# A change to a kernel

A Trainium2 kernel in Tile for eight cores. Each change is traced through the code before it is run; then its result is given, and at the end why.

## The inputs

From the reference program:

~~~python
kernel_name = 'mk_macaron_d2_jaxref_r4_25161d'
~~~

The reference program's inputs, by name, type and shape, before any split over the cores:

~~~text
L0_attn_x: bfloat16 [4, 512, 512]
L0_attn_qkv: bfloat16 [512, 1536]
L0_attn_o_proj: bfloat16 [512, 512]
L0_attn_gamma: bfloat16 [512]
L0_attn_beta: bfloat16 [512]
L0_ffn_W1: bfloat16 [2048, 512]
L0_ffn_W2: bfloat16 [512, 2048]
L0_ffn_W3: bfloat16 [2048, 512]
L1_attn_B: bfloat16 [256, 512]
L1_attn_C: bfloat16 [512, 256]
L1_attn_D: bfloat16 [512]
L1_ffn_gate_w: bfloat16 [1408, 512]
L1_ffn_up_w: bfloat16 [1408, 512]
L1_ffn_down_w: bfloat16 [512, 1408]
L1_ffn_gate_s: bfloat16 [1408]
L1_ffn_up_s: bfloat16 [1408]
L1_ffn_down_s: bfloat16 [512]
~~~

## The kernel

This version passes the check below.

~~~python
import numpy as np
import ml_dtypes
import concourse.bass as bass
from concourse import mybir
from concourse.masks import make_identity
from concourse.libnrt import PhysicalAddress, get_dma_mask_from_physical, logical_to_physical_core_id
from concourse.replica_groups import get_hbm_peer
BF = mybir.dt.bfloat16
F32 = mybir.dt.float32
ALU = mybir.AluOpType
ACT = mybir.ActivationFunctionType
AX = mybir.AxisListType
P = 128
D = 512
EPS = 1e-5
MASKED = -1e30
ALL = ("core_a", "core_b", "hbm")
GROUPS = [list(range(8))]
def input_shard_spec():
    return {
        "L0_attn_x": (("core_a", "core_b"), None, None),
        "L0_ffn_W1": (ALL, None),
        "L0_ffn_W2": (ALL, None),
        "L0_ffn_W3": (ALL, None),
        "L0_attn_o_proj": (None, "hbm"),
        "L1_attn_B": (ALL, None),
        "L1_attn_C": (ALL, None),
        "L1_ffn_gate_w": (ALL, None),
        "L1_ffn_up_w": (ALL, None),
        "L1_ffn_down_w": (ALL, None),
        "L1_ffn_gate_s": (ALL,),
        "L1_ffn_up_s": (ALL,),
        "L1_ffn_down_s": (ALL,),
    }
def _hadamard(n):
    h = np.ones((1, 1), np.float32)
    while h.shape[0] < n:
        h = np.block([[h, h], [h, -h]])
    return h
def _tables():
    had = _hadamard(P)
    had16 = np.kron(np.eye(8, dtype=np.float32), _hadamard(16))
    const = np.concatenate([had, had16], axis=1).astype(ml_dtypes.bfloat16)
    tri = np.where(np.arange(P)[None, :] <= np.arange(P)[:, None], 0.0, MASKED)
    zero = np.zeros((P, P))
    dead = np.full((P, P), MASKED)
    rows = []
    for h in range(2):
        rows.append(
            np.concatenate(
                [tri, zero if h else dead, zero, tri, zero, dead if h else zero], axis=1
            )
        )
    mask = np.concatenate(rows, axis=0).astype(ml_dtypes.bfloat16)
    return const, mask
def kernel(tc, ins, outs):
    nc = tc.nc
    out = outs[0]
    ins = {k: v[tuple(slice(None) for _ in v.shape)] for k, v in ins.items()}
    const_np, mask_np = _tables()
    const_d = nc.inline_tensor(const_np, name="k_const")
    mask_d = nc.inline_tensor(mask_np, name="k_mask")
    import contextlib
    with contextlib.ExitStack() as es:
        wp = es.enter_context(tc.sbuf_pool(name="wp", bufs=1))
        sp = es.enter_context(tc.sbuf_pool(name="sp", bufs=2))
        ps = es.enter_context(tc.psum_pool(name="ps", bufs=2))
        def psum(tag, shape, dt=F32):
            return ps.tile(shape, dt, name=f"ps_{tag}", tag=tag)
        es.enter_context(tc.manual_schedule())
        ident_t = wp.tile([P, P], BF, name="ident")
        make_identity(nc, ident_t[:])
        ident = ident_t[:]
        w1n = wp.tile([P, 2, D], BF, name="w1n", tag="w1n")
        w3n = wp.tile([P, 2, D], BF, name="w3n", tag="w3n")
        const = wp.tile([P, 2 * P], BF, name="const")
        had = const[:, 0:P]
        had16 = const[:, P : 2 * P]
        x_in = ins["L0_attn_x"]
        xb = [wp.tile([P, D], BF, name=f"xb{t}") for t in range(2)]
        nc.sync.dma_start(out=w1n[:, 0, :], in_=ins["L0_ffn_W1"][0:P, :])
        nc.scalar.dma_start(out=w3n[:, 0, :], in_=ins["L0_ffn_W3"][0:P, :])
        nc.scalar.dma_start(out=w1n[:, 1, :], in_=ins["L0_ffn_W1"][P : 2 * P, :])
        pid_sp = nc.sync.partition_id()
        h_sp, dk_sp = nc.sync.snap(pid_sp % 2), nc.sync.snap(pid_sp // 2)
        nc.sync.dma_start(out=xb[0][:], in_=x_in[0, bass.ds(h_sp * P, P), :])
        nc.sync.dma_start(out=xb[1][:], in_=x_in[0, bass.ds(384 - h_sp * P, P), :])
        nc.scalar.dma_start(out=w3n[:, 1, :], in_=ins["L0_ffn_W3"][P : 2 * P, :])
        nc.scalar.dma_start(out=const[:], in_=const_d[:, :])
        half2 = wp.tile([P, 2], F32, name="half2")
        nc.gpsimd.memset(half2[:], -0.5)
        half = half2[:, 0:1]
        srow = wp.tile([8, P], BF, name="srow")
        srow2 = wp.tile([9, P], BF, name="srow2")
        nc.gpsimd.memset(srow2[:], 0.0)
        m13 = [wp.tile([P, 1024], BF, name=f"m13_{k}", tag=f"m13_{k}") for k in range(2)]
        W1a = wp.tile([P, 8, 4, P], BF, name="W1a")
        W3a = wp.tile([P, 8, 4, P], BF, name="W3a")
        W13 = wp.tile([P, 8, 2, 4, P], BF, name="W13")
        m2 = wp.tile([P, 16, 64], BF, name="m2")
        W2g = wp.tile([P, 8, 16, 64], BF, name="W2g")
        NI = 176
        mgu = wp.tile([P, 8, NI], BF, name="mgu")
        GU = wp.tile([P, 8, 8, NI], BF, name="GU")
        ma = wp.tile([P, 512], BF, name="ma")
        MA = wp.tile([P, 8, 512], BF, name="MA")
        md = wp.tile([P, 960], BF, name="md")
        MD = wp.tile([P, 8, 960], BF, name="MD")
        kvp = [wp.tile([P, 8, P], BF, name=f"kvp{t}") for t in range(2)]
        oall = [wp.tile([P, 8, D], BF, name=f"oall{t}") for t in range(2)]
        shared = [W1a[:], W3a[:], W13[:], W2g[:], GU[:], MA[:], MD[:]] + [w[:] for w in kvp + oall]
        cc = es.enter_context(tc.collective(replica_groups=GROUPS, shared_outs=shared, sems=15))
        flat = "R p f -> S p R f"
        def gather(i, dst, src, acq):
            inc = cc.remote_dma_broadcast_einops(dst, src, remote_sem=cc.sems[i], repeat=flat)
            cc.wait_inc(cc.sems[i], inc, acquire=[acq])
        qkv = ins["L0_attn_qkv"]
        wqv = wp.tile([P, 3 * D], BF, name="wqv", tag="wqv")
        wo = wp.tile([P, 4, 256], BF, name="wo")
        w2n = wp.tile([P, 8, P], BF, name="w2n", tag="w2n")
        nc.sync.dma_start(
            out=w2n[:], in_=ins["L0_ffn_W2"].flatten().rearrange("(j p l) -> p j l", j=8, p=P)
        )
        wk = wp.tile([P, 2, D], BF, name="wk", tag="wk")
        dnn = wp.tile([64, 1408], BF, name="dnn")
        bn_ = wp.tile([32, D], BF, name="bn_")
        cn_ = wp.tile([64, 256], BF, name="cn_")
        gun = wp.tile([P, 4, D], BF, name="gun")
        mask = wp.tile([P, 768], BF, name="mask")
        def second_loads():
            nc.gpsimd.memset(wqv[0:1, 0:1], 0.0)
            nc.sync.dma_start(out=wqv[:], in_=qkv[bass.ds(dk_sp * P, P), :])
            nc.sync.dma_start(
                out=wk[:], in_=qkv[bass.ds(h_sp * 256, 256), D : 2 * D].rearrange("(k p) n -> p k n", p=P)
            )
            nc.sync.dma_start(out=wo[:], in_=ins["L0_attn_o_proj"].rearrange("(k p) n -> p k n", p=P))
            nc.sync.dma_start(out=srow[0:4, :], in_=ins["L0_attn_gamma"].rearrange("(k p) -> k p", p=P))
            nc.sync.dma_start(out=srow[4:8, :], in_=ins["L0_attn_beta"].rearrange("(k p) -> k p", p=P))
        def third_loads():
            nc.gpsimd.memset(gun[0:1, 0:1, 0:1], 0.0)
            nc.sync.dma_start(out=srow2[5:9, :], in_=ins["L1_attn_D"].rearrange("(k p) -> k p", p=P))
            nc.sync.dma_start(out=srow2[4:5, 0:64], in_=ins["L1_ffn_down_s"].unsqueeze(0))
            for w, nm in enumerate(("gate", "up")):
                ss = ins[f"L1_ffn_{nm}_s"].unsqueeze(0)
                nc.sync.dma_start(out=srow2[2 * w : 2 * w + 1, :], in_=ss[:, 0:P])
                nc.sync.dma_start(out=srow2[2 * w + 1 : 2 * w + 2, 0:48], in_=ss[:, P:NI])
            for w, nm in enumerate(("gate", "up")):
                src = ins[f"L1_ffn_{nm}_w"]
                nc.sync.dma_start(out=gun[:, 2 * w, :], in_=src[0:P, :])
                nc.sync.dma_start(out=gun[0:48, 2 * w + 1, :], in_=src[P:NI, :])
            nc.sync.dma_start(out=mask[:], in_=mask_d[bass.ds(h_sp * P, P), :])
            nc.sync.dma_start(out=dnn[:], in_=ins["L1_ffn_down_w"][:, :])
            nc.sync.dma_start(out=bn_[:], in_=ins["L1_attn_B"][:, :])
            nc.sync.dma_start(out=cn_[:], in_=ins["L1_attn_C"][:, :])
        def half_stats(st, x, h):
            nc.vector.bn_stats(out=st[:, h, :], in_=x[:, h * 256 : (h + 1) * 256])
        def new_stats(t):
            return sp.tile([P, 2, 6], F32, name=f"st{t}")
        def ln_start(st, attn=False):
            mv = sp.tile([P, 2], F32, name="mv")
            nc.vector.bn_aggr(out=mv[:], in_=st[:])
            ve = sp.tile([P, 2], F32, name="ve")
            n = 1
            if attn:
                nc.vector.tensor_scalar(
                    out=ve[:, 0:1], in0=mv[:, 1:2], scalar1=1.0 + EPS, scalar2=EPS * EPS, op0=ALU.mult, op1=ALU.add
                )
                n = 2
            nc.vector.tensor_scalar(
                out=ve[:, n - 1 : n], in0=mv[:, 1:2], scalar1=EPS, scalar2=None, op0=ALU.add
            )
            r = sp.tile([P, 2], F32, name="r")
            nc.gpsimd.tensor_tensor(out=r[:, 0:n], in0=ve[:, 0:n], in1=half2[:, 0:n], op=ALU.pow)
            return mv, r
        def normalize(x, mv, r):
            z = sp.tile([P, D], BF, name="z")
            nc.vector.tensor_scalar(
                out=z[:], in0=x, scalar1=mv[:, 0:1], scalar2=r[:, 0:1], op0=ALU.subtract, op1=ALU.mult
            )
            return z
        def transpose(z):
            pt = psum("tp", [P, 4, P], BF)
            for k in range(4):
                nc.tensor.transpose(pt[:, k, :], z[:, k * P : (k + 1) * P], ident)
            return pt
        def ln_T(x, st, t):
            yield 0, 0, 0
            mv, r = ln_start(st)
            yield 0, 2.1, 0
            z = normalize(x, mv, r)
            yield 0.3, 1.2, 0
            pt = transpose(z)
            zT = sp.tile([P, 4, P], BF, name=f"zT{t}")
            (nc.scalar.copy if stage[t + 1] else nc.vector.tensor_copy)(zT[:], pt[:])
            return z, zT
        def up(zT, nchunk, lhs, t, nb=None):
            hid = wp.tile([P, 16, P], BF, name=f"hid{t}", tag=f"hid{t}")
            groups = [(c, min(4, nchunk - c)) for c in range(0, nchunk, 4)]
            order = [(i, w) for i in range(len(groups)) for w in range(2)]
            if nb:
                order[0:4] = [(0, 0), (1, 0), (0, 1), (1, 1)]
            s = {}
            lat = 0.6
            for i, w in order:
                c0, n = groups[i]
                yield n * 0.265, lat, nb[w if i < 2 else 2] if nb else 0, 1
                lat = 0
                dst = psum("gu"[w], [P, 4, P])
                for j in range(n):
                    for k in range(4):
                        nc.tensor.matmul(
                            dst[:, j, :], lhsT=lhs(c0 + j, w, k), rhs=zT[:, k, :],
                            start=k == 0, stop=k == 3,
                        )
                if w == 0:
                    s[i] = sp.tile([P, 4, P], BF, name=f"s{t}")
                    nc.scalar.activation(s[i][:, 0:n, :], dst[:, 0:n, :], ACT.Silu)
                    continue
                nc.vector.tensor_tensor(
                    out=hid[:, c0 : c0 + n, :], in0=s[i][:, 0:n, :], in1=dst[:, 0:n, :], op=ALU.mult
                )
            return hid
        def ffn(x, zT, which, stage, t, nb=None, last=False, hook=None):
            n = 16 if which == 0 else 11
            lhs, rhs = (lhs0, rhs0) if which == 0 else (lhs1, rhs1)
            hid = yield from up(zT, n, lhs, t, nb)
            y = oall[t][:, 0, :] if last else sp.tile([P, D], F32, name=f"x{stage}_{t}", tag=f"x{t}")
            acc = [None, None]
            for c0, h in ((0, 0), (8, 0), (0, 1), (8, 1)) if which == 0 or last else ((0, 0), (0, 1), (8, 0), (8, 1)):
                cols = slice(h * 256, (h + 1) * 256)
                m = min(8, n - c0)
                yield m * 0.132, 0, nb[3] if nb else 0, 1
                if c0 == 0:
                    acc[h] = psum("acc", [P, 256])
                for c in range(c0, c0 + m):
                    nc.tensor.matmul(
                        acc[h][:], lhsT=hid[:, c, :], rhs=rhs(c, h), start=c == 0, stop=c == n - 1
                    )
                if hook:
                    hook(2 * h + c0 // 8)
                if c0 == 0:
                    continue
                yield 0, 0, 0
                nc.vector.tensor_tensor(out=y[:, cols], in0=acc[h][:], in1=x[:, cols], op=ALU.add)
                if last:
                    yield from store(y, t, h)
                else:
                    if h == 0:
                        st = new_stats(t)
                    half_stats(st, y, h)
            return None if last else (y[:], st)
        scal = wp.tile([P, 17], F32, name="scal")
        diag = wp.tile([P, 4, P], BF, name="diag")
        gus = scal[:, 8:12].rearrange("p (w q) -> p w q", w=2)
        dns = scal[0:64, 12:13]
        def prep():
            for hk in range(2):
                yield 0.9, 0, 0
                pt = psum("tp", [P, 8, P], BF)
                for w, src in enumerate((w1n, w3n)):
                    for dk in range(4):
                        nc.tensor.transpose(
                            pt[:, w * 4 + dk, :], src[:, hk, dk * P : (dk + 1) * P], ident
                        )
                nc.vector.tensor_copy(m13[hk][:, 0:512], pt[:, 0:4, :].rearrange("p a b -> p (a b)"))
                nc.scalar.copy(m13[hk][:, 512:1024], pt[:, 4:8, :].rearrange("p a b -> p (a b)"))
                if hk == 0:
                    gather(0, W1a[:].rearrange("p r b c -> p r (b c)"), m13[0][:, 0:512], W1a[:])
                    second_loads()
            fqv = wp.tile([P, 8, P], BF, name="fqv")
            fk = wp.tile([P, 4, 2, P], BF, name="fk")
            yield 0.8, 0, T_W2N
            t1 = wp.tile([P, 8, P], BF, name="t1", tag="t1")
            for hf in range(2):
                pt = psum("acc", [P, 4, P])
                for j in range(4):
                    nc.tensor.matmul(
                        pt[:, j, :], lhsT=w2n[:, hf * 4 + j, :], rhs=had16, start=True, stop=True
                    )
                (nc.vector.tensor_copy if hf else nc.scalar.copy)(t1[:, hf * 4 : hf * 4 + 4, :], pt[:])
            yield 0.8, 0.7, 0
            w2scale = 0.5 / float(np.sqrt(2048.0))
            for hf in range(2):
                pt = psum("acc", [P, 4, 8, 16])
                nc.tensor.matmul(
                    pt[:].rearrange("p j d c -> p (j d c)"),
                    lhsT=had,
                    rhs=t1[:, hf * 4 : hf * 4 + 4, :].rearrange("p j k -> p (j k)"),
                    start=True,
                    stop=True,
                )
                dst = m2[:, :, hf * 32 : (hf + 1) * 32].rearrange("p c (j d) -> p j d c", j=4)
                for j in range(4):
                    if j % 2:
                        nc.vector.tensor_scalar(
                            out=dst[:, j], in0=pt[:, j], scalar1=w2scale, scalar2=None, op0=ALU.mult
                        )
                    else:
                        nc.scalar.mul(dst[:, j], pt[:, j], w2scale)
            yield 0, 0, T_G1
            gather(13, W3a[:].rearrange("p r b c -> p r (b c)"), m13[0][:, 512:1024], W3a[:])
            gather(1, W13[:].rearrange("p r a b c -> p r (a b c)"), m13[1][:], W13[:])
            gather(2, W2g[:].rearrange("p r c d -> p r (c d)"), m2[:].rearrange("p c d -> p (c d)"), W2g[:])
            yield 0.9, 0, T_WQV
            pt = psum("tp", [P, 8, P], BF)
            for j in range(4):
                nc.tensor.transpose(pt[:, j, :], wqv[:, j * P : (j + 1) * P], ident)
                nc.tensor.transpose(pt[:, 4 + j, :], wqv[:, 2 * D + j * P : 2 * D + (j + 1) * P], ident)
            nc.vector.tensor_copy(fqv[:], pt[:])
            yield 0.05, 0, T_SROW
            pt = psum("tp", [P, 32], BF)
            nc.tensor.transpose(pt[:, 0:8], srow[:], ident[0:8, 0:8])
            nc.vector.tensor_copy(scal[:, 0:8], pt[:, 0:8])
            yield 0.8, 0, T_WK
            pt = psum("tp", [P, 4, 2, P], BF)
            for j in range(4):
                for e in range(2):
                    nc.tensor.transpose(pt[:, j, e, :], wk[:, e, j * P : (j + 1) * P], ident)
            nc.vector.tensor_copy(fk[:], pt[:])
            yield 0.9, 0.7, 0
            pt = psum("acc", [P, 2, 256])
            for j in range(4):
                nc.tensor.matmul(
                    pt[:, 0, :], lhsT=fqv[:, j, :], rhs=fk[:, j].rearrange("p e n -> p (e n)"),
                    start=j == 0, stop=j == 3,
                )
            for j in range(4):
                nc.tensor.matmul(pt[:, 1, :], lhsT=fqv[:, 4 + j, :], rhs=wo[:, j, :], start=j == 0, stop=j == 3)
            nc.scalar.copy(ma[:], pt[:].rearrange("p a b -> p (a b)"))
            gather(3, MA[:], ma[:], MA[:])
            third_loads()
            yield 0.1, 0, T_SROW2
            pt = psum("tp", [P, 32], BF)
            nc.tensor.transpose(pt[:, 0:9], srow2[:], ident[0:9, 0:9])
            nc.vector.tensor_copy(scal[:, 8:17], pt[:, 0:9])
            for k in range(4):
                nc.gpsimd.tensor_scalar(
                    out=diag[:, k, :], in0=ident, scalar1=scal[:, 13 + k : 14 + k], scalar2=None, op0=ALU.mult
                )
            yield 0, 0, T_GU
            for w in range(2):
                for q, n in ((0, P), (1, 48)):
                    nc.vector.tensor_scalar(
                        out=gun[0:n, 2 * w + q, :], in0=gun[0:n, 2 * w + q, :],
                        scalar1=gus[0:n, w, q : q + 1], scalar2=None, op0=ALU.mult,
                    )
            yield 0, 0, T_DN
            dsc = wp.tile([64, 1408], BF, name="dsc", tag="wqv")
            dview = dnn[:].rearrange("p (r i) -> p r i", r=8)
            dns2 = wp.tile([64, 1], F32, name="dns2")
            nc.vector.tensor_scalar(out=dns2[:], in0=dns, scalar1=0.5, scalar2=None, op0=ALU.mult)
            nc.vector.tensor_scalar(
                out=dsc[:, 0:1024].rearrange("p (r i) -> p r i", r=8), in0=dview[:, :, 0:P],
                scalar1=dns2[:], scalar2=None, op0=ALU.mult,
            )
            nc.vector.tensor_scalar(
                out=dsc[:, 1024:1408].rearrange("p (r i) -> p r i", r=8), in0=dview[:, :, P:NI],
                scalar1=dns2[:], scalar2=None, op0=ALU.mult,
            )
            lat = 1.2
            for w in range(2):
                for q, n in ((0, P), (1, 48)):
                    yield 0.25, lat, 0, 1
                    lat = 0
                    pt = psum("tp", [P, 4, P], BF)
                    for dk in range(4):
                        nc.tensor.transpose(
                            pt[:, dk, 0:n], gun[0:n, 2 * w + q, dk * P : (dk + 1) * P], ident[0:n, 0:n]
                        )
                    (nc.vector.tensor_copy if q else nc.scalar.copy)(
                        mgu[:, 4 * w : 4 * w + 4, q * P : q * P + n], pt[:, :, 0:n]
                    )
            yield 0.5, 0, 0, 1
            pt = psum("tp", [P, 11, 64], BF)
            for k in range(11):
                nc.tensor.transpose(pt[:, k, :], dsc[:, k * P : (k + 1) * P], ident[0:64, 0:64])
            nc.vector.tensor_copy(md[:, 0:704], pt[:].rearrange("p a b -> p (a b)"))
            yield 0.35, 0, 0, 1
            pt = psum("tp", [P, 256], BF)
            for k in range(4):
                nc.tensor.transpose(
                    pt[:, k * 32 : (k + 1) * 32], bn_[:, k * P : (k + 1) * P], ident[0:32, 0:32]
                )
            for k in range(2):
                nc.tensor.transpose(
                    pt[:, 128 + k * 64 : 192 + k * 64], cn_[:, k * P : (k + 1) * P], ident[0:64, 0:64]
                )
            nc.vector.tensor_copy(md[:, 704:960], pt[:])
            while len(exchanged) < 2:
                yield 0, 0.3, 0
            gather(9, MD[:], md[:], MD[:])
            gather(4, GU[:].rearrange("p r k i -> p r (k i)"), mgu[:].rearrange("p k i -> p (k i)"), GU[:])
        DN = MD[:, :, 0:704].rearrange("p r (k d) -> p k r d", k=11)
        BT = MD[:, :, 704:832].rearrange("p r (k n) -> p k r n", k=4)
        CT = MD[:, :, 832:960].rearrange("p r (k d) -> p k r d", k=2)
        BTc = wp.tile([P, 4, 8, 32], BF, name="BTc", tag="wk")
        BTf = BTc[:].rearrange("p k r n -> p k (r n)")
        GT = wp.tile([P, 8, 8, 48], BF, name="GT")
        GTf = GT[:].rearrange("p k r i -> p k (r i)")
        def a_lhs(k, m):
            return MA[:, 2 * k + m // 2, (m % 2) * P : (m % 2) * P + P]
        def m_rhs(k):
            return MA[:, 2 * k : 2 * k + 2, 256:512]
        def lhs0(c, w, k):
            if c < 8:
                return (W1a, W3a)[w][:, c, k, :]
            return W13[:, c - 8, w, k, :]
        def rhs0(c, h):
            return W2g[:, 4 * h : 4 * h + 4, 2 * (c % 8) + c // 8, :]
        def lhs1(c, w, k):
            if c < 8:
                return GU[:, c, 4 * w + k, 0:P]
            return GTf[:, 4 * w + k, (c - 8) * P : (c - 7) * P]
        def rhs1(c, h):
            return DN[:, c, 4 * h : 4 * h + 4]
        kv = [wp.tile([P, 8, P], BF, name=f"kv{t}", tag=("w2n", "t1")[t]) for t in range(2)]
        exchanged = []
        def exchange(t):
            for arm in tc.SwitchCoreId([mybir.EngineType.Pool], n=128):
                peer = get_hbm_peer(arm.pa)
                for i in range(2):
                    cols = slice(4 * i, 4 * i + 4)
                    cc.remote_dma(
                        kvp[t][:, cols], kv[t][:, cols], remote_sem=cc.sems[5 + 2 * t + i], pid=peer.peer_pid,
                        routing_id=peer.peer_routing_id, dma_engine_mask=peer.peer_dma_mask,
                    )
            for i in range(2):
                cc.wait_inc(
                    cc.sems[5 + 2 * t + i], 16, acquire=[kvp[t][:, 4 * i : 4 * i + 4]], expected_ns=2500
                )
            exchanged.append(t)
            if len(exchanged) == 2:
                stage[0] = 0
        def attn(x, st, t):
            yield 0, 0, 0
            mv, r = ln_start(st, attn=True)
            yield 0, 2.1, 0
            z = normalize(x, mv, r)
            yield 0.3, 0.75, T_MM
            pt = transpose(z)
            for k in range(4):
                nc.vector.tensor_scalar(
                    out=kv[t][:, k, :], in0=pt[:, k, :], scalar1=scal[:, k : k + 1],
                    scalar2=scal[:, 4 + k : 5 + k], op0=ALU.mult, op1=ALU.add,
                )
            yield 0.9, 0.8, 0
            pq = psum("g", [P, 4, P])
            for m in range(4):
                for k in range(4):
                    nc.tensor.matmul(
                        pq[:, m, :], lhsT=a_lhs(k, m), rhs=kv[t][:, k, :], start=k == 0, stop=k == 3
                    )
            q = sp.tile([P, 4, P], BF, name="qT")
            nc.vector.tensor_scalar(
                out=q[:], in0=pq[:], scalar1=1.0 / float(np.sqrt(512.0)), scalar2=None, op0=ALU.mult
            )
            yield 0.9, 0, 0
            pv = psum("u", [P, D])
            for k in range(4):
                nc.tensor.matmul(pv[:], lhsT=kv[t][:, k, :], rhs=m_rhs(k), start=k == 0, stop=k == 3)
            warm = sp.tile([P, 1], F32, name="warm")
            nc.scalar.activation(warm[:], half, ACT.Exp)
            nc.scalar.copy(kv[t][:, 4:8, :].rearrange("p a b -> p (a b)"), pv[:])
            exchange(t)
            z1 = sp.tile([P, D], F32, name="z1", tag="tmpf")
            nc.vector.tensor_scalar(
                out=z1[:], in0=x, scalar1=mv[:, 0:1], scalar2=r[:, 1:2], op0=ALU.subtract, op1=ALU.mult
            )
            xz = wp.tile([P, D], F32, name=f"xz{t}", tag=("w1n", "w3n")[t])
            nc.gpsimd.tensor_tensor(out=xz[:], in0=x, in1=z1[:], op=ALU.add)
            keys = [kv[0], kvp[0]] if t == 0 else [kv[0], kv[1], kvp[0], kvp[1]]
            nk = len(keys)
            mk = mask[:, 0:256] if t == 0 else mask[:, 256:768]
            sps = psum("u", [P, 4, P])
            sm = sps
            for i, kt in enumerate(keys):
                yield 0.27, 0, 0
                if i == 0:
                    nc.tensor.matmul(
                        sps[:, 0:nk, :], lhsT=ident, rhs=mk.rearrange("p (a b) -> p a b", b=P),
                        start=True, stop=False,
                    )
                for k in range(4):
                    nc.tensor.matmul(
                        sps[:, i, :], lhsT=q[:, k, :], rhs=kt[:, k, :], start=False, stop=i == nk - 1 and k == 3
                    )
            yield 0, 0, 0
            nm = sp.tile([P, 1], F32, name="nm")
            nc.vector.reduce_max(
                out=nm[:], in_=sm[:, 0:nk, :].rearrange("p a b -> p (a b)"), axis=AX.X, negate=True
            )
            yield 0, 0.3, 0
            pr = sp.tile([P, 4, P], BF, name="pr")
            rsum = sp.tile([P, 1], F32, name="rsum")
            nc.scalar.activation(pr[:, 0:nk, :], sm[:, 0:nk, :], ACT.Exp, bias=nm[:], accum_out=rsum[:])
            yield nk * 0.07, 0.9, 0
            ppt = psum("tp", [P, 4, P], BF)
            for i in range(nk):
                nc.tensor.transpose(ppt[:, i, :], pr[:, i, :], ident)
            prT = sp.tile([P, 4, P], BF, name="prT")
            nc.vector.tensor_copy(prT[:, 0:nk, :], ppt[:, 0:nk, :])
            rinv = sp.tile([P, 1], F32, name="rinv")
            nc.vector.reciprocal(out=rinv[:], in_=rsum[:])
            y = sp.tile([P, D], F32, name=f"x2_{t}", tag=f"x{t}")
            yield nk * 0.265, 0.5, 0
            acc = psum("acc", [P, D])
            for i, kt in enumerate(keys):
                nc.tensor.matmul(
                    acc[:], lhsT=prT[:, i, :], rhs=kt[:, 4:8, :].rearrange("p a b -> p (a b)"),
                    start=i == 0, stop=i == nk - 1,
                )
            yield 0, 0, 0
            for h in range(2):
                cols = slice(h * 256, (h + 1) * 256)
                nc.vector.scalar_tensor_tensor(
                    out=y[:, cols], in0=acc[:, cols], scalar=rinv[:], in1=xz[:, cols], op0=ALU.mult, op1=ALU.add
                )
                if h == 0:
                    st = new_stats(t)
                half_stats(st, y, h)
            return y[:], st
        def ssm(x, st, t):
            z, zT = yield from ln_T(x, st, t)
            yield 0.53, 0.6, 0
            pst = psum("g", [P, 4, P])
            for m in range(2):
                for k in range(4):
                    nc.tensor.matmul(
                        pst[:, m, :], lhsT=BTf[:, k, m * P : (m + 1) * P], rhs=zT[:, k, :],
                        start=k == 0, stop=k == 3,
                    )
            stt = sp.tile([P, 2, P], BF, name="stt")
            nc.scalar.activation(stt[:], pst[:, 0:2, :], ACT.Tanh)
            y = sp.tile([P, D], F32, name=f"x5_{t}", tag=f"x{t}")
            lat = 0.5
            for h in range(2):
                cols = slice(h * 256, (h + 1) * 256)
                yield 0.4, lat, 0
                lat = 0
                pc = psum("gu"[h], [P, 256])
                acc = pc[:]
                for k in range(2):
                    nc.tensor.matmul(
                        pc[:, k * P : (k + 1) * P], lhsT=zT[:, 2 * h + k, :], rhs=diag[:, 2 * h + k, :],
                        start=k == 0, stop=False,
                    )
                for m in range(2):
                    nc.tensor.matmul(
                        acc, lhsT=stt[:, m, :], rhs=CT[:, m, 4 * h : 4 * h + 4], start=False, stop=m == 1
                    )
                yield 0, 0, 0
                nc.vector.tensor_tensor(out=y[:, cols], in0=acc, in1=x[:, cols], op=ALU.add)
                if h == 0:
                    st = new_stats(t)
                half_stats(st, y, h)
            return y[:], st
        def links(base, node=0):
            phys = [logical_to_physical_core_id(base + r, node) for r in range(8)]
            dst = PhysicalAddress.from_phys(phys[0], node_id=node)
            return [(dst, get_dma_mask_from_physical(p, phys[0])) for p in phys]
        def store(y, t, h):
            yield 0, 0, 0
            if t == 0 and h == 0:
                return
            c, n = (0, 512) if t == 0 else (h * 256, 256)
            cols = slice(c, c + n)
            sem = cc.sems[14 if t == 0 else 11 + h]
            total = sum(bin(m).count("1") for _, m in links(0)[1:])
            for arm in tc.SwitchCoreId([mybir.EngineType.Pool, mybir.EngineType.SP], n=512):
                rank = arm.logical % 8
                if rank == 0:
                    cc.wait_inc(sem, total, acquire=[oall[t][:, 1:8, cols]], expected_ns=2000)
                    for hh in range(2):
                        row = hh * P if t == 0 else 384 - hh * P
                        nc.sync.dma_start(
                            out=out[:, row : row + P, c : c + n].rearrange("b p d -> p b d"),
                            in_=oall[t][:, :, c : c + n].rearrange("p (b h) d -> p h b d", h=2)[:, hh],
                        )
                    continue
                dst, mask = links(arm.logical // 8 * 8, arm.node_id_4)[rank]
                cc.remote_dma(
                    oall[t][:, rank, cols], oall[t][:, 0, cols], remote_sem=sem, pid=dst.pnc, routing_id=dst.rid,
                    dma_engine_mask=mask,
                )
        T_H, T_W2, T_MM = (17.3, 23.0, 28.9), 34.6, 37.5
        T_G1, T_W2N, T_WQV, T_WK, T_SROW, T_SROW2, T_GU, T_DN = 16.2, 15.0, 19.0, 19.8, 21.0, 35.6, 44.2, 46.5
        def regroup(i):
            if i == 0:
                nc.vector.tensor_copy(BTc[:], BT)
            for w in range(2 * i, 2 * i + 2):
                nc.vector.tensor_copy(GT[:, w], GU[:, :, w, P:NI])
        stage = [9, 0, 0]
        def stream(t):
            x = xb[t][:]
            yield 0, 0, 13.0
            st = new_stats(t)
            for h in range(2):
                half_stats(st, x, h)
            _, zT = yield from ln_T(x, st, t)
            stage[t + 1] += 1
            x, st = yield from ffn(x, zT, 0, 1, t, nb=T_H + (T_W2,))
            stage[t + 1] += 1
            x, st = yield from attn(x, st, t)
            _, zT = yield from ln_T(x, st, t)
            stage[t + 1] += 1
            x, st = yield from ffn(x, zT, 0, 3, t, hook=regroup if t == 1 else None)
            _, zT = yield from ln_T(x, st, t)
            stage[t + 1] += 1
            x, st = yield from ffn(x, zT, 1, 4, t)
            stage[t + 1] += 1
            x, st = yield from ssm(x, st, t)
            _, zT = yield from ln_T(x, st, t)
            stage[t + 1] += 1
            yield from ffn(x, zT, 1, 6, t, last=True)
        now = 11.5
        live = [[g, next(g), now, i] for i, g in enumerate((prep(), stream(0), stream(1)))]
        def ready_at(w):
            return max(w[2] + w[1][1], w[1][2])
        def rank(w):
            return len(w[1]) > 3, stage[w[3]], w[3]
        while live:
            now = max(now, min(ready_at(w) for w in live))
            w = min((w for w in live if ready_at(w) <= now), key=rank)
            now += w[1][0] * (1.6 if now < 22.0 else 1.0)
            w[2] = now
            try:
                w[1] = next(w[0])
            except StopIteration:
                live.remove(w)
~~~

## The check

Each version is built for the chip and then run in the instruction-level simulator with its race detector on. The run must end, and the outputs must be finite and agree with the reference within bounds. A version can fail by a data race, a semaphore race, a deadlock, NaN or inf, wrong values, a read of memory that it has not written, or a refusal by the build. The simulator fills memory that was never written with NaN and refuses most reads of bytes that still belong to an earlier tile. Tile gives a tile its slot at its first write; tiles of one tag take their slots in the order in which the code first writes them, while other ready work may be reordered; a deadlock over slots is found when the kernel is built. The race detector takes semaphore waits and drains, with what follows from them, as order. Queue order serves between TensorE's matmuls and transposes, except in the row-tile case below; on another engine it does not order a compute instruction's write after an earlier compute instruction's read, whatever the distance. It also counts as data races, when nothing orders them, two engines on one PSUM bank and 32-partition quadrant, reads included; two matmuls from different row tiles of one tiling mode into one bank and quadrant; and two Pool instructions in which different Q7 cores both read or both write the same 16 partitions, the cores being counted from each operand's start partition. A wait on an engine's compute instruction covers its earlier compute instructions. Most reads of SBUF or PSUM bytes last written under another tensor's name are refused, padding included.

## Change 1, to the kernel above

~~~diff
--- before.py
+++ after.py
@@ -159,18 +159,18 @@
         def ln_start(st, attn=False):
             mv = sp.tile([P, 2], F32, name="mv")
             nc.vector.bn_aggr(out=mv[:], in_=st[:])
-            ve = sp.tile([P, 2], F32, name="ve")
-            n = 1
+            r = sp.tile([P, 2], F32, name="r")
+            nc.gpsimd.tensor_scalar(
+                out=r[:, 0:1], in0=mv[:, 1:2], scalar1=EPS, scalar2=-0.5, op0=ALU.add, op1=ALU.pow
+            )
             if attn:
+                ve = sp.tile([P, 1], F32, name="ve")
                 nc.vector.tensor_scalar(
-                    out=ve[:, 0:1], in0=mv[:, 1:2], scalar1=1.0 + EPS, scalar2=EPS * EPS, op0=ALU.mult, op1=ALU.add
-                )
-                n = 2
-            nc.vector.tensor_scalar(
-                out=ve[:, n - 1 : n], in0=mv[:, 1:2], scalar1=EPS, scalar2=None, op0=ALU.add
-            )
-            r = sp.tile([P, 2], F32, name="r")
-            nc.gpsimd.tensor_tensor(out=r[:, 0:n], in0=ve[:, 0:n], in1=half2[:, 0:n], op=ALU.pow)
+                    out=ve[:], in0=mv[:, 1:2], scalar1=1.0 + EPS, scalar2=EPS * EPS, op0=ALU.mult, op1=ALU.add
+                )
+                nc.gpsimd.tensor_scalar(
+                    out=r[:, 1:2], in0=ve[:], scalar1=-0.5, scalar2=None, op0=ALU.pow
+                )
             return mv, r
         def normalize(x, mv, r):
             z = sp.tile([P, D], BF, name="z")
@@ -203,15 +203,19 @@
             lat = 0.6
             for i, w in order:
                 c0, n = groups[i]
-                yield n * 0.265, lat, nb[w if i < 2 else 2] if nb else 0, 1
-                lat = 0
-                dst = psum("gu"[w], [P, 4, P])
-                for j in range(n):
-                    for k in range(4):
-                        nc.tensor.matmul(
-                            dst[:, j, :], lhsT=lhs(c0 + j, w, k), rhs=zT[:, k, :],
-                            start=k == 0, stop=k == 3,
-                        )
+                dst = None
+                for j0 in range(0, n, 2):
+                    m = min(2, n - j0)
+                    yield m * 0.265, lat, nb[w if i < 2 else 2] if nb else 0, 1
+                    lat = 0
+                    dst = dst or psum("gu"[w], [P, 4, P])
+                    for j in range(j0, j0 + m):
+                        for k in range(4):
+                            nc.tensor.matmul(
+                                dst[:, j, :], lhsT=lhs(c0 + j, w, k), rhs=zT[:, k, :],
+                                start=k == 0, stop=k == 3,
+                            )
+                yield 0, 0, 0
                 if w == 0:
                     s[i] = sp.tile([P, 4, P], BF, name=f"s{t}")
                     nc.scalar.activation(s[i][:, 0:n, :], dst[:, 0:n, :], ACT.Silu)
@@ -226,16 +230,18 @@
             hid = yield from up(zT, n, lhs, t, nb)
             y = oall[t][:, 0, :] if last else sp.tile([P, D], F32, name=f"x{stage}_{t}", tag=f"x{t}")
             acc = [None, None]
-            for c0, h in ((0, 0), (8, 0), (0, 1), (8, 1)) if which == 0 or last else ((0, 0), (0, 1), (8, 0), (8, 1)):
+            for c0, h in ((0, 0), (8, 0), (0, 1), (8, 1)) if which == 0 or (last and t) else ((0, 0), (0, 1), (8, 0), (8, 1)):
                 cols = slice(h * 256, (h + 1) * 256)
                 m = min(8, n - c0)
-                yield m * 0.132, 0, nb[3] if nb else 0, 1
-                if c0 == 0:
-                    acc[h] = psum("acc", [P, 256])
-                for c in range(c0, c0 + m):
-                    nc.tensor.matmul(
-                        acc[h][:], lhsT=hid[:, c, :], rhs=rhs(c, h), start=c == 0, stop=c == n - 1
-                    )
+                for c1 in range(c0, c0 + m, 4):
+                    m1 = min(4, c0 + m - c1)
+                    yield m1 * 0.132, 0, nb[3] if nb else 0, 1
+                    if c1 == 0:
+                        acc[h] = psum("acc", [P, 256])
+                    for c in range(c1, c1 + m1):
+                        nc.tensor.matmul(
+                            acc[h][:], lhsT=hid[:, c, :], rhs=rhs(c, h), start=c == 0, stop=c == n - 1
+                        )
                 if hook:
                     hook(2 * h + c0 // 8)
                 if c0 == 0:
@@ -357,24 +363,22 @@
                 out=dsc[:, 1024:1408].rearrange("p (r i) -> p r i", r=8), in0=dview[:, :, P:NI],
                 scalar1=dns2[:], scalar2=None, op0=ALU.mult,
             )
-            lat = 1.2
             for w in range(2):
                 for q, n in ((0, P), (1, 48)):
-                    yield 0.25, lat, 0, 1
-                    lat = 0
+                    yield 0.25, 0, T_FILL, 1
                     pt = psum("tp", [P, 4, P], BF)
                     for dk in range(4):
                         nc.tensor.transpose(
                             pt[:, dk, 0:n], gun[0:n, 2 * w + q, dk * P : (dk + 1) * P], ident[0:n, 0:n]
                         )
-                    (nc.vector.tensor_copy if q else nc.scalar.copy)(
+                    nc.scalar.copy(
                         mgu[:, 4 * w : 4 * w + 4, q * P : q * P + n], pt[:, :, 0:n]
                     )
             yield 0.5, 0, 0, 1
             pt = psum("tp", [P, 11, 64], BF)
             for k in range(11):
                 nc.tensor.transpose(pt[:, k, :], dsc[:, k * P : (k + 1) * P], ident[0:64, 0:64])
-            nc.vector.tensor_copy(md[:, 0:704], pt[:].rearrange("p a b -> p (a b)"))
+            nc.scalar.copy(md[:, 0:704], pt[:].rearrange("p a b -> p (a b)"))
             yield 0.35, 0, 0, 1
             pt = psum("tp", [P, 256], BF)
             for k in range(4):
@@ -385,7 +389,7 @@
                 nc.tensor.transpose(
                     pt[:, 128 + k * 64 : 192 + k * 64], cn_[:, k * P : (k + 1) * P], ident[0:64, 0:64]
                 )
-            nc.vector.tensor_copy(md[:, 704:960], pt[:])
+            nc.scalar.copy(md[:, 704:960], pt[:])
             while len(exchanged) < 2:
                 yield 0, 0.3, 0
             gather(9, MD[:], md[:], MD[:])
@@ -429,8 +433,6 @@
                     cc.sems[5 + 2 * t + i], 16, acquire=[kvp[t][:, 4 * i : 4 * i + 4]], expected_ns=2500
                 )
             exchanged.append(t)
-            if len(exchanged) == 2:
-                stage[0] = 0
         def attn(x, st, t):
             yield 0, 0, 0
             mv, r = ln_start(st, attn=True)
@@ -489,11 +491,10 @@
             nc.vector.reduce_max(
                 out=nm[:], in_=sm[:, 0:nk, :].rearrange("p a b -> p (a b)"), axis=AX.X, negate=True
             )
-            yield 0, 0.3, 0
             pr = sp.tile([P, 4, P], BF, name="pr")
             rsum = sp.tile([P, 1], F32, name="rsum")
             nc.scalar.activation(pr[:, 0:nk, :], sm[:, 0:nk, :], ACT.Exp, bias=nm[:], accum_out=rsum[:])
-            yield nk * 0.07, 0.9, 0
+            yield nk * 0.07, (1.2, 1.75)[t], 0
             ppt = psum("tp", [P, 4, P], BF)
             for i in range(nk):
                 nc.tensor.transpose(ppt[:, i, :], pr[:, i, :], ident)
@@ -521,7 +522,7 @@
             return y[:], st
         def ssm(x, st, t):
             z, zT = yield from ln_T(x, st, t)
-            yield 0.53, 0.6, 0
+            yield 0.8, 0.65, 0
             pst = psum("g", [P, 4, P])
             for m in range(2):
                 for k in range(4):
@@ -532,18 +533,18 @@
             stt = sp.tile([P, 2, P], BF, name="stt")
             nc.scalar.activation(stt[:], pst[:, 0:2, :], ACT.Tanh)
             y = sp.tile([P, D], F32, name=f"x5_{t}", tag=f"x{t}")
-            lat = 0.5
+            pc = [psum(tag, [P, 256]) for tag in "gu"]
+            for k in range(4):
+                nc.tensor.matmul(
+                    pc[k // 2][:, k % 2 * P : (k % 2 + 1) * P], lhsT=zT[:, k, :], rhs=diag[:, k, :],
+                    start=k % 2 == 0, stop=False,
+                )
+            lat = 0.3
             for h in range(2):
                 cols = slice(h * 256, (h + 1) * 256)
-                yield 0.4, lat, 0
+                yield 0.27, lat, 0
                 lat = 0
-                pc = psum("gu"[h], [P, 256])
-                acc = pc[:]
-                for k in range(2):
-                    nc.tensor.matmul(
-                        pc[:, k * P : (k + 1) * P], lhsT=zT[:, 2 * h + k, :], rhs=diag[:, 2 * h + k, :],
-                        start=k == 0, stop=False,
-                    )
+                acc = pc[h][:]
                 for m in range(2):
                     nc.tensor.matmul(
                         acc, lhsT=stt[:, m, :], rhs=CT[:, m, 4 * h : 4 * h + 4], start=False, stop=m == 1
@@ -583,13 +584,14 @@
                     dma_engine_mask=mask,
                 )
         T_H, T_W2, T_MM = (17.3, 23.0, 28.9), 34.6, 37.5
-        T_G1, T_W2N, T_WQV, T_WK, T_SROW, T_SROW2, T_GU, T_DN = 16.2, 15.0, 19.0, 19.8, 21.0, 35.6, 44.2, 46.5
+        T_G1, T_W2N, T_WQV, T_WK, T_SROW, T_SROW2, T_GU, T_DN = 16.2, 15.0, 20.6, 20.6, 21.0, 35.6, 44.2, 46.0
+        T_FILL = 48.3
         def regroup(i):
             if i == 0:
                 nc.vector.tensor_copy(BTc[:], BT)
             for w in range(2 * i, 2 * i + 2):
                 nc.vector.tensor_copy(GT[:, w], GU[:, :, w, P:NI])
-        stage = [9, 0, 0]
+        stage = [0, 0, 0]
         def stream(t):
             x = xb[t][:]
             yield 0, 0, 13.0
~~~

### Trace

1. Hunks in order.
- `ln_start`: the first rsqrt becomes one Pool `tensor_scalar` (add, then pow) on `mv[:, 1:2]`; `ve` shrinks to [P,1], attention only; `r` columns come from one or two Pool ops.
- `up`: each group of up to four chunks splits into pairs with yields; a `g`/`u` tile stays open across them.
- `ffn`: the down loop is cut in fours; the last FFN of stream 0 takes the order holding both `acc` tiles.
- `prep`: fills start at `T_FILL`; more copies go to `nc.scalar.copy`.
- `exchange` loses `stage[0] = 0`; `stage` starts at `[0, 0, 0]`.
- `attn`: one yield removed, one latency changed.
- `ssm`: `pc` tiles for both halves are opened together, with the diagonal matmuls hoisted.
- `T_WQV`, `T_WK`, `T_DN` change; `T_FILL` is new.

2. `ln_start`. `mv[:, 1:2]` is written by `bn_aggr` on VectorE and read by Pool; Tile tracks that dependency. All operands are fp32 SBUF and the scalars are immediates. The passing code already runs `ALU.pow` on Pool through `tensor_tensor`, and `tensor_scalar` on Pool for `diag`. The value is (var+EPS)^-0.5, as before. For attention, column 1 previously held pow of `ve[:, 1:2]` = var+EPS and column 0 held pow of `ve[:, 0:1]` = var(1+EPS)+EPS².

3. That ordering needs checking: are the two columns now swapped? In the old attention path `n = 2`, column 0 was the double-normalisation factor, and `normalize` uses `r[:, 0:1]`, while `z1` uses `r[:, 1:2]`. The new code puts (var+EPS)^-0.5 in column 0 and the var(1+EPS)+EPS² form in column 1. So they are swapped, and no reader changed: `normalize` still reads 0:1 and `z1` still reads 1:2.

4. How large is the effect? The ratio of arguments is (v(1+1e-5)+1e-10)/(v+1e-5). For v near 1 they differ by about 1e-10: (1+1e-5+1e-10) against (1+1e-5). For v = 0.1, 0.100001 against 0.10001, so about 4.5e-5 in the root. For v = 4, about 4e-5/4 = 1e-5, again about 4e-6 in the root. `z` is bf16, whose step is near 4e-3. Only a variance far below 0.1 would show it. The residual `x` starts from drawn inputs and has no visible reason to be that small. The swap is a real change in meaning but is far below bf16 rounding.

5. `up`. With n = 4, j0 = 0 opens `dst`, j0 = 2 reuses it through `dst = dst or psum(...)`; with n = 3 (c0 = 8 of 11) the pairs are 2 and 1. `dst = None` precedes each group, so nothing carries over. Each chunk closes its four-matmul accumulation before the next `start`, so clearing the bank's bits loses no open sum. `Silu` follows the last pair.

6. Can open `g`/`u` tiles exceed two slots? `up` holds one tile of one tag at a time. `attn` opens and reads `pq` and `pv` within a step, and holds `sps` in `u`. `ssm` reads `pst` by `Tanh` before `pc` opens, then holds one `g` and one `u`. Each stream therefore holds at most one per tag, two in all. If stream 1 has half a `g` group, `pst` takes the other slot, and `pc[0]` reuses that slot after `Tanh`, already issued. Slots come from the free pool, so stream 1's open bank need not be freed first.

7. `acc`. The FFNs with `which == 0` and attention hold one per stream; FFN 4, and now FFN 6 of stream 0, hold two. A third allocation meanwhile would deadlock. `rank` puts fillers by stage, then stream number. While stream 0 is in FFN 6 down at stage 6, stream 1 can be in `ssm` or `ln_T` (no `acc`), or at FFN 6, where the tie goes to stream 0. If stream 1 is still in FFN 4 it has the lower stage and latency 0, so it finishes before stream 0 reaches its down half.

8. FFN 4 of stream 0 against FFN 3 of stream 1: stage 3 beats 4, so stream 1's down half completes first; if stream 1 lags in attention, stream 0 still owes `ln_T` gaps and 5.8 µs of up work before opening `acc`. In FFN 4 against FFN 4, stream 0 wins the tie. `prep` opens `acc` only up to the `ma` step, near 25, before `T_W2` at 34.6, and reads each in its own step.

9. Down-loop trips: c0 = 0 gives c1 = 0, 4; c0 = 8 with n = 11 gives c1 = 8, m1 = 3, stopping at c = 10. `hook` still fires once per (c0, h), indices 0 to 3. For stream 0 last, h = 0 is written to `y` before h = 1, and `store` sends only at h = 1.

10. Are `GU`, `MD` and `GT` written before being read? `prep` fills are ready at 48.3 and have stage 0, ahead of all fillers, about 1.85 µs of work; the gathers follow once `exchanged` holds two. `regroup` runs in stream 1's FFN 3 down half, after its own exchange and more than 8 µs of up work. Stream 0's FFN 4 reads `GTf` only at group 2; stream 1 at stage 3 has run its hooks by then, since it takes precedence once in FFN 3. The gap total of stream 1's attention and `ln_T`, about 9.8 µs, is short of stream 0's 12.7 µs FFN 3 plus `ln_T` and two groups.

11. `ssm` sums: k = 0 starts columns 0:128 of `pc[0]`, clearing the bank's bits; k = 1 overwrites 128:256 where bits are clear; the two `stt` matmuls then add. k = 2, 3 do the same in `pc[1]`, a different tag and bank. `diag` is written near 35.6.

12. ScalarE copies read bf16 from PSUM and write SBUF, which is legal. `mv` and `r` remain one held pair per stream in two slots. Shifted `T_WQV` and `T_WK` keep `prep`'s internal order, and `scal` and `MA` precede attention at 37.5.

13. Forecast: no certain fault is found. The swapped columns are numerically negligible unless variance is far below 0.1. The riskiest new access is stream 0's pair of open `acc` tiles in its last FFN, closed by `return len(w[1]) > 3, stage[w[3]], w[3]`. Residual risk is a slot deadlock from finer interleaving.

Verdict before the run: it passes the check (chance of passing: 77 in 100).

### Result

The version was refused by the build.

~~~text
AssertionError: tensor_scalar on nc.gpsimd: op0=add and op1=pow must each be one of bypass, add, subtract, mult, max, min, is_equal, is_gt, is_ge, is_le, is_lt, the Pool engine's TENSOR_SCALAR op set (neuron-cc: NCC_IXCG966 "Instruction engine check failed (Pool)"; a bit-vector op pair is a Vector-engine-only form there, NCC_IBIR766). not_equal and the bit-vector ops run on nc.vector.tensor_scalar; divide, pow, mod and abs_max on neither engine's tensor_scalar
~~~

## Trying a fix

The message refuses a Pool `tensor_scalar` with `op0=add` and `op1=pow`: `pow` is outside the Pool set for that instruction, and Vector's `tensor_scalar` lacks it too. The change set this off in `ln_start`, at the line with `scalar2=-0.5`. The attention-only Pool call with `op0=ALU.pow` is the same slip and would be refused next. Step 2 inferred legality from the old `tensor_tensor` pow and from `diag`, which uses `mult`. A repair needs an allowed add on Pool, followed by the accepted `tensor_tensor` pow against `half2`; this keeps the ordinary rsqrt off VectorE, as the change intended. Since both columns are computed there, the same patch restores their meanings, swapped as step 3 found: column 0 for `normalize`, the last for `z1`.

~~~diff
--- before.py
+++ after.py
@@ -161,15 +161,14 @@
             nc.vector.bn_aggr(out=mv[:], in_=st[:])
             r = sp.tile([P, 2], F32, name="r")
+            ve = sp.tile([P, 2], F32, name="ve")
+            n = 2 if attn else 1
+            if attn:
+                nc.vector.tensor_scalar(
+                    out=ve[:, 0:1], in0=mv[:, 1:2], scalar1=1.0 + EPS, scalar2=EPS * EPS, op0=ALU.mult, op1=ALU.add
+                )
             nc.gpsimd.tensor_scalar(
-                out=r[:, 0:1], in0=mv[:, 1:2], scalar1=EPS, scalar2=-0.5, op0=ALU.add, op1=ALU.pow
-            )
-            if attn:
-                ve = sp.tile([P, 1], F32, name="ve")
-                nc.vector.tensor_scalar(
-                    out=ve[:], in0=mv[:, 1:2], scalar1=1.0 + EPS, scalar2=EPS * EPS, op0=ALU.mult, op1=ALU.add
-                )
-                nc.gpsimd.tensor_scalar(
-                    out=r[:, 1:2], in0=ve[:], scalar1=-0.5, scalar2=None, op0=ALU.pow
-                )
+                out=ve[:, n - 1 : n], in0=mv[:, 1:2], scalar1=EPS, scalar2=None, op0=ALU.add
+            )
+            nc.gpsimd.tensor_tensor(out=r[:, 0:n], in0=ve[:, 0:n], in1=half2[:, 0:n], op=ALU.pow)
             return mv, r
         def normalize(x, mv, r):
~~~

Pool now runs only `add` in `tensor_scalar` and the `pow` form that the first kernel already built. All operands start at partition 0, so each Q7 core keeps its own partitions, and Tile orders the add, the Vector write and the pow. The tiles have their old sizes. The remaining risk is what the refusal hid: slots of `acc`, `g` and `u` under the finer interleaving, or a late gather. The orders traced in steps 6 to 10 make that moderate. Chance of passing: 79 in 100.

The patched version passed the check.

The patched version passed the build and the check but was not run on a chip. The patch cures the fault and adds no order beyond the operands' own. It gives up the one-instruction add and pow: every call has two Pool operations. Restoring the columns was not tested alone. The forecast's "Pool now runs only `add` in `tensor_scalar`" holds within `ln_start`; the `diag` line on Pool uses `mult`. No other place needs mending.

## Why change 1 failed

An operator is admitted per engine and per instruction form, and the build's message is the source of that rule. Data, slots and order play no part in the refusal. Before the change the exponent came as a tensor, `half2`, in another kind of instruction, whose `pow` the build accepts, and the additions ran in VectorE's `tensor_scalar` with `mult` and `add`.

On a chip. The build refuses this version, so no program exists and nothing reaches a chip.

The trace in hindsight. Step 2 went wrong when it joined an operator taken from one instruction to the form of another. No line of the passing code showed that pair. The passing code gave a hint: `nc.gpsimd.memset(half2[:], -0.5)` fills a constant tile that supplies the exponent as a tensor.

Step 3 was right that the columns of `r` were swapped against `normalize` and `z1`, and the patched version puts them back. Step 4's figure for v = 4 is loose: the arguments differ by about 3e-5, a relative 7.5e-6, which gives the step's end figure of about 4e-6 in the root. Whether the swapped columns would stay within bounds was not run.

Step 13's "no certain fault is found" was false, since the operator pair is refused whatever the data. The slot deadlock that it named as residual risk did not appear: the finer interleaving and the pair of open `acc` tiles stand unchanged in the patched version, which passed.

To carry over. When an edit moves an operator such as `pow` from `tensor_tensor` to `tensor_scalar` on Pool, check that operator against the allowed set of the new instruction form; use of the operator in one form and of the form with another operator does not show the pair to be legal.
